# Rescheduling the end of the five-sweep graph kernel: an earlier post in sweep 3, an earlier own-scale, and a last row closed and stored in two halves

A Trainium2 kernel in raw Bass, reviewed for correctness before it was run.

## The reference

~~~python
import numpy as np
import jax
import jax.numpy as jnp
def _softmax(x, axis=-1):
    return jax.nn.softmax(x, axis=axis)
def _gelu(x):
    return jax.nn.gelu(x, approximate=True)
def _silu(x):
    return jax.nn.silu(x)
def _sigmoid(x):
    return jax.nn.sigmoid(x)
def _layernorm(x, axis=-1, eps=1e-05):
    m = jnp.mean(x, axis=axis, keepdims=True)
    v = jnp.var(x, axis=axis, keepdims=True)
    return (x - m) / jnp.sqrt(v + eps)
def _scatter_add(tgt, idx, src, axis=0):
    return tgt.at[idx].add(src)
def _segment_sum(src, seg, n):
    return jax.ops.segment_sum(src, seg, n)
kernel_name = 'mk_adj_preln_d4_adj_r2_058dcc'
def setup_inputs(seed: int=0):
    np.random.seed(seed)
    _w = jnp.asarray
    def _rec_inputs():
        import jax
        import jax.numpy as jnp
        _gk = jax.random.key(seed)
        x = -0.000929 + 1 * jax.random.normal(jax.random.fold_in(_gk, 1), (8192, 64), jnp.float32)
        _a = jax.random.bernoulli(jax.random.fold_in(_gk, 2), 0.00195312, (8192, 8192))
        _a = jnp.logical_or(_a, jnp.eye(8192, dtype=bool))
        _af = _a.astype(jnp.float32)
        _af = _af * jax.random.uniform(jax.random.fold_in(_gk, 3), (8192, 8192), jnp.float32, 0.05, 1)
        adj = _af
        return (x, adj)
    x, adj = _rec_inputs()
    def _L0_gnn_setup():
        import jax, jax.numpy as jnp
        import numpy as np
        HOP = 2
        N = 8192
        HIDDEN = 64
        key = jax.random.key(seed)
        k1, k2, k3 = jax.random.split(key, 3)
        user_embs = jax.random.normal(k1, (N, HIDDEN), dtype=jnp.float32)
        adj = jax.random.uniform(k2, (N, N), dtype=jnp.float32)
        limit = float(np.sqrt(6.0 / (2 * HIDDEN + HIDDEN)))
        W = jax.random.uniform(k3, (HOP, 2 * HIDDEN, HIDDEN), dtype=jnp.float32, minval=-limit, maxval=limit)
        return {'user_embs': user_embs, 'adj': adj, 'W': W}
    _L0_gnn_all = _L0_gnn_setup()
    _L0_gnn_in = {k: v for k, v in _L0_gnn_all.items() if k in ('W',)}
    del _L0_gnn_all
    def _L1_gnn_setup():
        import jax, jax.numpy as jnp
        import numpy as np
        N = 8192
        IN_F = 64
        OUT_F = 64
        key = jax.random.key(seed)
        k_x, k_adj, k_w = jax.random.split(key, 3)
        x = jax.random.normal(k_x, (N, IN_F), dtype=jnp.float32)
        adj = jax.random.uniform(k_adj, (N, N), dtype=jnp.float32)
        std = float(np.sqrt(2.0 / (IN_F + OUT_F)))
        weight = jax.random.normal(k_w, (IN_F, OUT_F), dtype=jnp.float32) * std
        bias = jnp.zeros((OUT_F,), dtype=jnp.float32)
        return {'x': x, 'adj': adj, 'weight': weight, 'bias': bias}
    _L1_gnn_all = _L1_gnn_setup()
    _L1_gnn_in = {k: v for k, v in _L1_gnn_all.items() if k in ('weight', 'bias')}
    del _L1_gnn_all
    def _L2_gnn_setup():
        import jax, jax.numpy as jnp
        import numpy as np
        P_DROP = 0.1
        key = jax.random.key(seed)
        k1, k2, k3 = jax.random.split(key, 3)
        N, D = (8192, 64)
        x = jax.random.normal(k1, (N, D), dtype=jnp.float32)
        adj = jax.random.uniform(k2, (N, N), dtype=jnp.float32)
        u = jax.random.uniform(k3, (N, D), dtype=jnp.float32)
        return {'x': x, 'adj': adj, 'u': u}
    _L2_gnn_all = _L2_gnn_setup()
    _L2_gnn_in = {k: v for k, v in _L2_gnn_all.items() if k in ('u',)}
    del _L2_gnn_all
    def _L3_gnn_setup():
        import jax, jax.numpy as jnp
        import numpy as np
        N = 8192
        F = 64
        O = 64
        key = jax.random.key(seed)
        k1, k2, k3 = jax.random.split(key, 3)
        features = jax.random.normal(k1, (N, F), dtype=jnp.float32)
        adj = jax.random.uniform(k2, (N, N), dtype=jnp.float32)
        W = jax.random.normal(k3, (O, 2 * F), dtype=jnp.float32)
        return {'features': features, 'adj': adj, 'W': W}
    _L3_gnn_all = _L3_gnn_setup()
    _L3_gnn_in = {k: v for k, v in _L3_gnn_all.items() if k in ('W',)}
    del _L3_gnn_all
    return {'x': x, 'adj': adj, 'L0_gnn_W': _L0_gnn_in['W'], 'L1_gnn_weight': _L1_gnn_in['weight'], 'L1_gnn_bias': _L1_gnn_in['bias'], 'L2_gnn_u': _L2_gnn_in['u'], 'L3_gnn_W': _L3_gnn_in['W']}
def reference(x, adj, L0_gnn_W, L1_gnn_weight, L1_gnn_bias, L2_gnn_u, L3_gnn_W):
    import jax
    import jax.numpy as jnp
    def _L0_gnn_ref(user_embs, adj, W):
        import jax, jax.numpy as jnp
        import numpy as np
        HOP = 2
        N = 8192
        HIDDEN = 64
        x = user_embs
        for k in range(HOP):
            agg = adj @ x
            x = jnp.tanh(jnp.concatenate([agg, x], axis=1) @ W[k])
        return x
    def _L1_gnn_ref(x, adj, weight, bias):
        import jax, jax.numpy as jnp
        import numpy as np
        N = 8192
        IN_F = 64
        OUT_F = 64
        support = jnp.matmul(x, weight)
        output = jnp.matmul(adj, support)
        return output + bias
    def _L2_gnn_ref(x, adj, u):
        import jax, jax.numpy as jnp
        import numpy as np
        P_DROP = 0.1
        keep = (u >= P_DROP).astype(x.dtype)
        x_drop = x * keep / (1.0 - P_DROP)
        return jnp.matmul(adj, x_drop)
    def _L3_gnn_ref(features, adj, W):
        import jax, jax.numpy as jnp
        import numpy as np
        N = 8192
        F = 64
        O = 64
        deg = jnp.sum(adj, axis=1, keepdims=True)
        neigh = adj @ features / (deg + 1.0)
        data = jnp.concatenate([features, neigh], axis=-1)
        return data @ W.T
    h = jnp.maximum(_layernorm(x, axis=-1), 0.0)
    x = x + _L0_gnn_ref(h, adj, L0_gnn_W)
    h = jnp.maximum(_layernorm(x, axis=-1), 0.0)
    x = x + _L1_gnn_ref(h, adj, L1_gnn_weight, L1_gnn_bias)
    h = jnp.maximum(_layernorm(x, axis=-1), 0.0)
    x = x + _L2_gnn_ref(h, adj, L2_gnn_u)
    h = jnp.maximum(_layernorm(x, axis=-1), 0.0)
    x = x + _L3_gnn_ref(h, adj, L3_gnn_W)
    return x
_drawn_inputs = setup_inputs
def setup_inputs(seed=0):
    import zlib
    import numpy as np
    out = dict(_drawn_inputs(seed))
    spreads = {'L1_gnn_bias': (0.0, 0.444)}
    factors = {}
    for name, (base, spread) in spreads.items():
        noise = np.random.default_rng([zlib.crc32(name.encode()), seed]).standard_normal(out[name].shape)
        drawn = base * np.exp(spread * noise) if base else spread * noise
        out[name] = jnp.asarray(drawn.astype(out[name].dtype))
    for name, factor in factors.items():
        out[name] = (out[name] * factor).astype(out[name].dtype)
    return out
~~~

## The kernel before

This version passed the check below.

Parts that the change does not touch are left out, as marked.

~~~python
import concourse.bass as bass
from concourse import mybir
from contextlib import ExitStack
N = 8192
F = 64
P = 128
BLOCK = 512
NB = N // BLOCK
TPB = BLOCK // P
SQUARE = 32
QUARTERS = P // SQUARE
SQUARES = BLOCK // SQUARE
HALF = BLOCK // 2
NT = N // P
SWEEPS = 5
GROUP = 4
NGROUPS = NT // GROUP
X_LOADS = ((0, 0, 4), (1, 4, 8), (3, 8, 16))
RING = 8
HELD = 3
KEPT = (14, 15)
FILL_UP = {2: (6, 7, 8, 9, 10, 11, 12, 13), 4: (7, 8, 9, 10, 11, 12, 13)}
FILLS = {2: (1, 1, 3, 1, 1, 1), 4: (3, 1, 2, 1, 0, 0)}
FILL_DOWN = (1, 3, 4, 5, 6, 2, 7, 8, 9)
RETAINED = tuple((NB - 1, j) for j in range(HELD))
FILL_LAST = tuple((NB - 1, j) for j in (1, 2, 3, 4, NB - 1))
DEGREES_LATER = (0, 1, 2, 3, 4, 5, 6, 7, 8)
DEGREES_AT = 10
DEGREES_BELOW_EARLY = (1, 2)
FILL_HELD = (1, 2)
SHARE = 1.0
TOGETHER = 2
READY_AT = 4
EPS = 1e-5
P_DROP = 0.1
WITH_OWN_OPERAND = (1, 2, 5)
FIRST_CONSTS = 2
LATER_CONSTS = 6
CONSTS_AT = 3
# ... lines 40 to 51 left out
ROWS = [Row(r) for r in range(SWEEPS * NB)]
ROW_OF = {(row.sweep, row.i): row for row in ROWS}
# ... lines 54 to 56 left out
def make_plan():
    plan, count = [], [0]
    def extend(steps):
        for step in steps:
            if callable(step):
# ... lines 62 to 77 left out
    def early(i, js):
        blocks(ROW_OF[1, i], js, "early")
        plan.append(("added_both", plan[-1][1]))
    def row_of(row, post_at, hoisted=False, between=None):
        n_single = 0 if hoisted else len(row.single)
        total = n_single + len(row.double)
# ... lines 84 to 105 left out
    def upwards(sweep, between=None):
# ... lines 107 to 132 left out
        for i in range(NB - 2, -1, -1):
            row = ROW_OF[sweep, i]
            if i >= NB - 4:
                plan.append(("first", row))
                turning = [("turn", row)] if row.own else []
                if i == NB - 2:
                    plan.extend(turning)
                if i < NB - 2 and fills[NB - i]:
                    takings = fill_with(fills[NB - i], False)
                    plan.append(("post", ROWS[row.r - 1]))
                    plan.extend(takings)
                    plan.extend(turning)
                    if i == NB - 3:
                        fill_with(fills[NB - i + 1])
                    blocks(row, row.double, "double")
                else:
                    blocks(row, row.double, "double", {1: [("post", ROWS[row.r - 1])] if i < NB - 2 else []})
                plan.append(("doubles", row))
            else:
                row_of(row, 1, between=between)
    def downwards(row):
        if row.i >= 1 and row.i - 1 not in FILL_UP[row.sweep + 1] and row.i - 1 not in KEPT:
            late(row.sweep + 1, row.i - 1, [row.i - 1])
    for row in ROWS[:NB]:
        groups = [(k, [row.i - 1]) for k in range(row.i + 2, NB)] if row.i else []
        at_first = min(1, len(row.single) - 1)
        begin = 3 if row.i == 1 else 2
        starts = [min(begin + c, len(row.single) - 1) for c in range(len(groups))]
        for n, j in enumerate(row.single):
            plan.append(("block", Block(count[0], row, j, "single", n == 0, n == len(row.single) - 1)))
            count[0] += 1
            if n == (at_first if row.r else NB // 2):
                if row.r:
                    plan.append(("post", ROWS[row.r - 1]))
                plan.append(("turn", row))
            for start, (k, js) in zip(starts, groups):
                if start == n:
# ... lines 170 to 175 left out
    upwards(2)
    first, second, third = ROWS[2 * NB: 2 * NB + 3]
    fill = [*FILL_DOWN]
    late(3, fill[0], [fill[0]])
    plan.append(("post", ROWS[2 * NB - 1]))
    takings = [late(3, i, [i], False) for i in fill[1:4]]
    plan.extend(takings[:2])
    blocks(first, first.single, "single")
    plan.append(("first", first))
    plan.extend(takings[2:])
    taking = late(3, fill[4], [fill[4]], False)
    plan.append(("post", first))
    plan.append(taking)
    for i in fill[5:8]:
        late(3, i, [i])
    blocks(second, second.double, "double")
    plan.append(("doubles", second))
    downwards(second)
    plan.append(("post", second))
    blocks(third, third.double[:1], "double")
    late(3, fill[8], [fill[8]])
    blocks(third, third.double[1:], "double")
    plan.append(("doubles", third))
    downwards(third)
    for row in ROWS[2 * NB + 3: 3 * NB]:
        row_of(row, 1)
        downwards(row)
    open_blocks = {i: [*range(i, -1, -1)] for i in range(NB)}
    due = [0.0]
    unturned = [*ROWS[4 * NB:]]
    def of_sweep_5(i, n):
        done = i + 1 if n >= READY_AT else i + 2
        def some():
            due[0] += 1 / SHARE
            ready = {k: [j for j in js if j >= done and (k, j) not in FILL_LAST] for k, js in open_blocks.items()}
            while due[0] >= TOGETHER and any(ready.values()):
                k = max(ready, key=lambda k: (min(len(ready[k]), TOGETHER), max([0, *ready[k]]), k))
                js = ready.pop(k)[:TOGETHER]
                due[0] -= len(js)
                open_blocks[k] = [j for j in open_blocks[k] if j not in js]
                late(SWEEPS, k, js)
        def own():
            if i < DEGREES_AT and n in (3, 5) and unturned and unturned[0].i >= done:
                plan.append(("turn", unturned.pop(0)))
        return [some, own]
    upwards(4, of_sweep_5)
    unposted = [ROWS[4 * NB - 1]]
    for row in ROWS[4 * NB:]:
        row.single = open_blocks[row.i]
        steps = []
        if row.i == NB - 1 or row.i == NB - 2 or row.i % 2:
            steps = [("post", of) for of in unposted]
            unposted = []
        unposted.append(row)
        if len(row.single) == 1:
            blocks(row, row.single, "single")
            plan.append(("first", row))
            plan.extend(steps)
        else:
            blocks(row, row.single, "single", {1: steps})
            plan.append(("first", row))
        if row.i == 9:
            plan.extend(("turn", of) for of in unturned)
        if row.i == 5:
            plan.extend(("turn_rest", of) for of in unturned)
    for row in unposted:
        plan.append(("post", row))
    return plan
PLAN = make_plan()
BLOCKS = [block for what, block in PLAN if what == "block"]
ADDED = [last for what, last in PLAN if what in ("added", "added_both")]
DEGREE_BLOCKS = [
    b for b in BLOCKS
    if b.row.sweep == 1 and b.kind == "single" and (b.row.i not in DEGREES_LATER or b.j == b.row.i)
    or b.row.sweep == 1 and b.kind == "double" and b.row.i in DEGREES_BELOW_EARLY
    or b.row.sweep == 2 and b.kind == "double" and b.row.i in DEGREES_LATER
    or b.row.sweep == 3 and b.kind == "double" and b.row.i not in DEGREES_BELOW_EARLY]
DEGREE_GROUPS = len({b.row.r for b in DEGREE_BLOCKS})
PARTS = 3
def degree_part(row):
    return row.sweep - 1
class Load:
    def __init__(self, place, slot, turn, first):
        self.place, self.slot, self.turn, self.uses = place, slot, turn, [first]
def make_loads():
    loads, of, kept, held, retained, turns = [], [], {}, {}, {}, {}
    for b in BLOCKS:
        i, j = b.row.i, b.j
        if i == j and i in KEPT and i in kept:
            load = kept[i]
            load.uses.append(b)
        elif i == j and b.kind == "late" and b.row.sweep < SWEEPS and i in held:
            load = held.pop(i)
            load.uses.append(b)
        elif (i, j) in retained:
            load = retained[i, j]
            load.uses.append(b)
        else:
            place = "ring"
            if i == j and i in KEPT:
                place = "kept"
            elif i == j and (b.kind == "single" and b.row.sweep in (1, 3) and i not in FILL_UP[b.row.sweep + 1]
                             or b.kind == "late" and b.row.sweep == 3 and i in FILL_HELD):
                place = "held"
            elif b.row.sweep == 3 and (i, j) in RETAINED:
                place = "held"
            n = turns[place] = turns.get(place, -1) + 1
# ... lines 283 to 285 left out
            if place == "kept":
                kept[i] = load
            elif place == "held" and i == j:
                held[i] = load
            elif place == "held":
                retained[i, j] = load
        of.append(load)
    return loads, of
LOADS, LOAD_OF = make_loads()
def used(row, kind):
    return next(b.number for b in BLOCKS if b.row is row and b.kind == kind and b.last) + 1
def rows_with_doubles(r):
    return sum(bool(row.double) for row in ROWS[: r + 1])
def rows_with_first(r):
    return sum(bool(row.single or not row.double) for row in ROWS[: r + 1])
def turned_by_tensor(row):
    return row.sweep == 2 and row.i == NB - 1
def closed_by_tensor(row):
    return row.sweep != 4 or row.i > NB - 4
def posts(r):
    return sum(closed_by_tensor(row) for row in ROWS[: r + 1])
def rows_turned_back(r):
# ... lines 308 to 314 left out
SPARE = [("spare", 0), ("spare", 1)]
SINGLE = [("single_acc", 0), ("single_acc", 1)]
IDLE_FOR = 24
# ... lines 318 to 348 left out
PLACE_OF, USED_BEFORE = make_places()
# ... lines 350 to 365 left out
FRESH, HELD_OVER = make_begun()
def gnn_kernel(nc, adj, x, w_both, w_own, bias, u, identity, ones, out):
    f32 = mybir.dt.float32
    ALU = mybir.AluOpType
    ACT = mybir.ActivationFunctionType
    ctx = ExitStack()
    with ctx:
        def sb(name, shape):
            return ctx.enter_context(nc.sbuf_tensor(name, shape, f32))
        def bank(name):
            return ctx.enter_context(nc.psum_tensor(name, [P, BLOCK], f32))
        def sem(name):
            return ctx.enter_context(nc.semaphore(name))
# ... lines 379 to 382 left out
        partial = sb("partial", [P, NB, BLOCK])
        resid = sb("resid", [P, NT, F])
        w_stack = sb("w_stack", [P, SWEEPS, F])
        bias_sb = sb("bias_sb", [P, F])
        ident = sb("ident", [P, P])
# ... lines 388 to 409 left out
        spare = [bank(f"spare{i}") for i in range(2)]
        banks = {"spare": spare, "single_acc": single_acc}
        def bank_of(key):
            name, n = PLACE_OF[key]
            return banks[name][n]
        places = {"ring": ring, "held": held, "kept": kept}
        loaded = {"ring": [sem(f"ring_loaded{i}") for i in range(RING)],
                  "held": [sem(f"held_loaded{i}") for i in range(HELD)],
                  "kept": [sem(f"kept_loaded{i}") for i in range(len(KEPT))]}
        x_loaded = [sem(f"x_loaded{i}") for i in range(len(X_LOADS))]
        first_consts = sem("first_consts")
        later_consts = sem("later_consts")
        u_loaded = [sem(f"u_loaded{i}") for i in range(2)]
        out_stored = [sem(f"out_stored{i}") for i in range(2)]
        eps_set = sem("eps_set")
        blocks_used = sem("blocks_used")
        turned = sem("turned")
        posted = sem("posted")
        turned_back = sem("turned_back")
        deg_summed = sem("deg_summed")
        deg_turned = sem("deg_turned")
        fold_made = sem("fold_made")
        deg_squared = sem("deg_squared")
        deg_cleared = sem("deg_cleared")
        step = sem("step")
        deg_added = sem("deg_added")
        deg_folded = sem("deg_folded")
        first_taken = sem("first_taken")
        partial_added = sem("partial_added")
        added_taken = sem("added_taken")
        sums_ready = sem("sums_ready")
        natural_taken = sem("natural_taken")
        deg_taken = sem("deg_taken")
        var_ready = sem("var_ready")
        first_ready = sem("first_ready")
        norm_ready = sem("norm_ready")
        partial_saved = sem("partial_saved")
# ... lines 447 to 452 left out
        def data_of(b):
            load = LOAD_OF[b.number]
            return places[load.place][:, load.slot, :]
        def wait_loaded(wait_ge, b):
            load = LOAD_OF[b.number]
            wait_ge(loaded[load.place][load.slot], 16 * (load.turn + 1))
        def wait_saved(wait_ge, r):
            first = rows_with_doubles(min(r, NB - 1))
# ... lines 461 to 470 left out
        def wait_operand(wait_ge, sweep, j):
            if sweep == 1:
                wait_ge(first_ready, j * TPB // GROUP + 1)
            elif sweep == 2:
                wait_ge(tanh_ready, ROW_OF[1, j].r + 1)
            else:
                wait_ge(norm_ready, ROW_OF[sweep - 1, j].r + 1 - NB)
        def tiles(i):
            return slice(i * TPB, (i + 1) * TPB)
        def half_of(half):
            return slice(half * F, (half + 1) * F)
        def nodes_of(half):
            return slice(half * HALF, (half + 1) * HALF)
        block = ctx.enter_context(nc.Block())
        @block.sync
        def _(sp):
            last_in = {}
            for n, load in enumerate(LOADS):
                b = load.uses[0]
                for piece, (at, first, end) in enumerate(X_LOADS):
                    if at == n:
                        cut = slice(first * GROUP, end * GROUP)
                        sp.dma_start(resid[:, cut, :], x[:, cut, :]).then_inc(x_loaded[piece], 16)
                old = last_in.get((load.place, load.slot))
                if old:
# ... lines 496 to 499 left out
                sp.dma_start(places[load.place][:, load.slot, :], adj[b.row.i, b.j])\
                    .then_inc(loaded[load.place][load.slot], 16)
        @block.gpsimd
        def _(pool):
# ... lines 504 to 510 left out
        def _(pe):
# ... lines 512 to 530 left out
            def wait_place(key):
                for what, of in USED_BEFORE[key]:
                    if what == "added":
                        wait_new(added_taken, ADDED.index(of) + 1)
                    elif what == "turn":
                        wait_new(own_ready, rows_with_own(of.r))
                    elif what == "single":
                        wait_new(first_taken, rows_with_first(of.r))
                    else:
                        wait_new(deg_taken, 1)
# ... lines 541 to 554 left out
            def early_or_late(b):
                if b.first:
                    wait_place(b.number)
                    group_bank[0] = bank_of(b.number)
                return (two_products if b.kind == "early" else one_product)(b, group_bank[0])
            def turn(row):
                wait_new(later_consts, 16 * LATER_CONSTS)
                wait_operand(wait_new, row.sweep, row.i)
                wait_place(("turn", row.r))
                acc = bank_of(("turn", row.r))
                for k in range(2):
                    for h in range(2):
                        t = 2 * h + k
                        last = nc.tensor.matmul(acc[half_of(h), k * P:(k + 1) * P], operand[:, row.i * TPB + t, half_of(row.half)], ident[:, :], start=True, stop=True)
                last.then_inc(turned, 1)
            def post(row):
                if row.double:
                    wait_new(sums_ready, rows_with_doubles(row.r))
                else:
                    wait_new(first_taken, rows_with_first(row.r))
                if row.sweep == 1:
                    wait_new(first_consts, 16 * FIRST_CONSTS)
                else:
                    wait_new(later_consts, 16 * LATER_CONSTS)
                if turned_by_tensor(row):
                    wait_new(own_ready, rows_with_own(row.r))
                elif row.own:
                    wait_new(squares_ready, rows_in_squares(row.r))
                if row.r >= 2:
                    before = ROWS[row.r - 2]
                    if before.sweep <= 2:
                        wait_new(tanh_ready, before.r + 1)
                    else:
                        wait_new(natural_taken, before.r + 1 - 2 * NB)
                acc = natural[row.r % 2]
                stacked = partial[:, row.i, :] if row.sweep == SWEEPS else stack[:, row.r % 2, :]
                for t in range(TPB):
                    for c in range(2):
                        nodes = slice(t * P + c * F, t * P + (c + 1) * F)
                        last = nc.tensor.matmul(acc[half_of(c), t * F:(t + 1) * F], stacked[:, nodes],
                                                w_stack[:, row.sweep - 1, :], start=True, stop=True)
                last.then_inc(posted, 1)
            def degrees(row):
                wait_new(fold_made, 1)
                wait_new(deg_cleared, 1)
                wait_new(deg_squared, DEGREE_GROUPS)
                wait_place(("degree", row.r))
                acc = bank_of(("degree", row.r))
                for part in range(PARTS):
                    last = nc.tensor.matmul(acc[:, 0:NB * SQUARES], fold_sb[:, :],
                                            deg_quarter[:, part].rearrange("p i b -> p (i b)"), start=part == 0, stop=part == PARTS - 1)
                last.then_inc(deg_summed, 1)
            for what, of in PLAN:
                if what == "block":
                    wait_operand(wait_new, of.row.sweep, of.j)
                    if of.kind in ("double", "early"):
# ... lines 611 to 613 left out
                    multiply[of.kind](of).then_inc(blocks_used, 1)
                elif what == "turn" and turned_by_tensor(of):
                    turn(of)
                elif what == "post" and closed_by_tensor(of):
                    post(of)
                elif what == "degree":
                    degrees(of)
        @block.scalar
        def _(act):
            deviations = [0]
            def deviation(n, slot):
                deviations[0] += 1
                act.wait_ge(var_ready, deviations[0])
                nc.scalar.activation(sd[:, slot, 0:n], moments[:, slot, 0:n, 1], ACT.Sqrt, bias=eps[:, 0:1]).then_inc(sd_ready, 1)
            def scale_own(row):
                wait_operand(act.wait_ge, row.sweep, row.i)
                act.wait_ge(deg_taken, 1)
                if row.r >= (SWEEPS - 1) * NB + 2:
                    act.wait_ge(squares_ready, rows_in_squares(row.r - 2))
                for t in range(TPB):
                    last = nc.scalar.activation(scaled[:, row.r % 2, t], operand[:, row.i * TPB + t, half_of(row.half)],
                                                ACT.Copy, scale=deg_plus[:, row.i, t:t + 1])
                last.then_inc(own_scaled, 1)
            act.wait_ge(eps_set, 1)
            for g in range(2):
                deviation(GROUP, g % 2)
            act.wait_ge(weights_cleared, 1)
            upper, lower = half_of(0), half_of(1)
            act.dma_start(w_stack[upper, 0, :], w_both[upper, 0, :]).then_inc(first_consts, 16)
            act.dma_start(w_stack[lower, 0, :], w_own[upper, 0, :]).then_inc(first_consts, 16)
            def load_constants():
                act.dma_start(w_stack[upper, 2:SWEEPS:2, :], w_both[upper, 2:SWEEPS:2, :]).then_inc(later_consts, 16)
                act.dma_start(w_stack[upper, 1, :], w_own[lower, 0, :]).then_inc(later_consts, 16)
                act.dma_start(w_stack[lower, 1:4:2, :], w_both[lower, 1:4:2, :]).then_inc(later_consts, 16)
                act.dma_start(w_stack[lower, 4, :], w_own[lower, 1, :]).then_inc(later_consts, 16)
                for to, of in ((bias_sb, bias), (ident, identity)):
                    act.dma_start(to[:], of[:]).then_inc(later_consts, 16)
            for g in range(2, NGROUPS):
                deviation(GROUP, g % 2)
            for what, row in PLAN:
                if what in ("block", "added", "added_both"):
                    continue
                slot = row.r % 2
                if what == "doubles" and row.sweep > 1:
                    act.wait_ge(blocks_used, used(row, "double"))
                    other = half_of(1 - row.half)
                    nc.scalar.copy(partial[other, row.i, :], double_acc[slot][other, :]).then_inc(partial_saved, 1)
                elif what == "turn" and row.sweep == SWEEPS:
                    scale_own(row)
                elif what == "turn" and turned_by_tensor(row):
                    act.wait_ge(turned, rows_with_own(row.r))
                    got = bank_of(("turn", row.r))
                    for h in range(2):
                        last = nc.scalar.copy(stack[half_of(1 - row.half), slot, nodes_of(h)], got[half_of(h), 0:HALF])
                    last.then_inc(own_ready, 1)
                elif what == "post":
                    if row.r == CONSTS_AT:
                        load_constants()
                    if row.sweep <= 2:
                        act.wait_ge(posted, posts(row.r))
                        got = natural[slot][:, 0:TPB * F].rearrange("p (t f) -> p t f", t=TPB)
                        to = operand[:, tiles(row.i), F:2 * F] if row.sweep == 1 else tanh_out[:, slot]
                        nc.scalar.activation(to, got, ACT.Tanh).then_inc(tanh_ready, 1)
                    if row.sweep in (2, 3, 4):
                        deviation(TPB, 0)
                    if row.sweep == SWEEPS:
                        act.wait_ge(natural_taken, row.r + 1 - 2 * NB)
                        act.dma_start(out[:, tiles(row.i), :], resid[:, tiles(row.i), :]).then_inc(out_stored[slot], 16)
            for s in out_stored:
                act.wait_ge(s, 16 * NB // 2)
        @block.vector
        def _(dve):
            steps = [0]
            def link(instruction):
                steps[0] += 1
                instruction.then_inc(step, 1)
                dve.wait_ge(step, steps[0])
            norms = [0]
            def variances(values, n, slot):
                for t in range(n):
                    last = nc.vector.bn_stats(stats[:, slot, t, :], values[:, t, :])
                link(last)
                for t in range(n):
                    last = nc.vector.bn_aggr(moments[:, slot, t, :], stats[:, slot, t, :])
                last.then_inc(var_ready, 1)
            def normalize(values, n, slot):
                norms[0] += 1
                dve.wait_ge(sd_ready, norms[0])
                link(nc.vector.reciprocal(rsd[:, 0:n], sd[:, slot, 0:n]))
                for t in range(n):
                    last = nc.vector.tensor_scalar(centred[:, t, :], values[:, t, :], moments[:, slot, t, 0:1],
                                                   rsd[:, t:t + 1], ALU.subtract, ALU.mult)
                link(last)
            def first_variances(g):
                dve.wait_ge(x_loaded[next(n for n, (_, _, end) in enumerate(X_LOADS) if g < end)], 16)
                variances(resid[:, g * GROUP:(g + 1) * GROUP, :], GROUP, g % 2)
            def first_operand(g):
                if g + 1 < NGROUPS:
                    first_variances(g + 1)
                cut = slice(g * GROUP, (g + 1) * GROUP)
                normalize(resid[:, cut, :], GROUP, g % 2)
                nc.vector.tensor_scalar_max(operand[:, cut, 0:F], centred[:, :, :], 0.0).then_inc(first_ready, 1)
            def make_folding():
# ... lines 717 to 722 left out
            def add_degrees(n, b):
                acc, data = deg_part[:, :], data_of(b)
                fresh = n == 0 or DEGREE_BLOCKS[n - 1].row is not b.row
                if fresh and n:
                    dve.wait_ge(deg_squared, folds[0])
# ... lines 728 to 734 left out
                dve.wait_ge(deg_added, n + 1)
                if n + 1 == len(DEGREE_BLOCKS) or DEGREE_BLOCKS[n + 1].row is not b.row:
                    folds[0] += 1
                    nc.vector.tensor_tensor(acc[:, 0:BLOCK], acc[:, 0:BLOCK], acc[:, BLOCK:], ALU.add)\
# ... lines 739 to 751 left out
            def turn_in_squares(row, features=range(F // SQUARE)):
                if row.sweep == SWEEPS:
                    dve.wait_ge(own_scaled, row.r + 1 - (SWEEPS - 1) * NB)
                    before = ROW_OF[SWEEPS - 1, row.i]
                    dve.wait_ge(*((sums_ready, rows_with_doubles(before.r)) if before.double else (first_taken, rows_with_first(before.r))))
                    own, stacked = scaled[:, row.r % 2], partial[:, row.i, :]
                else:
# ... lines 759 to 762 left out
                for c in features:
                    at = (1 - row.half) * F + c * SQUARE
                    to = stacked[at:at + SQUARE, :].rearrange("p (t n) -> p t n", t=TPB)
                    for q in range(QUARTERS):
                        part = slice(q * SQUARE, (q + 1) * SQUARE)
                        last = nc.vector.transpose(to[:, :, part], own[part, :, c * SQUARE:(c + 1) * SQUARE])
                if F // SQUARE - 1 in features:
                    last.then_inc(squares_ready, 1)
            def wait_stack(row):
                if closed_by_tensor(ROWS[row.r - 2]):
                    dve.wait_ge(posted, posts(row.r - 2))
                else:
                    dve.wait_ge(turned_back, rows_turned_back(row.r - 2))
            def turn_back(row):
                dve.wait_ge(sums_ready, rows_with_doubles(row.r))
                for c in range(F // SQUARE):
                    at = row.half * F + c * SQUARE
                    sums = stack[at:at + SQUARE, row.r % 2, :].rearrange("p (t n) -> p t n", t=TPB)
                    for q in range(QUARTERS):
                        part = slice(q * SQUARE, (q + 1) * SQUARE)
                        last = nc.vector.transpose(by_node[part, :, c * SQUARE:(c + 1) * SQUARE], sums[:, :, part])
                last.then_inc(turned_back, 1)
                dve.wait_ge(turned_back, rows_turned_back(row.r))
            def take_first(row):
                if row.double and not row.single:
                    return
                if 2 <= row.r < (SWEEPS - 1) * NB:
                    wait_stack(row)
                part = half_of(row.half)
                stacked = partial[part, row.i, :] if row.sweep == SWEEPS else stack[part, row.r % 2, :]
                if row.single:
                    dve.wait_ge(blocks_used, used(row, "single"))
                wait_partial(dve.wait_ge, row)
                if added_to(row):
                    dve.wait_ge(added_taken, added_to(row))
                if not row.single:
                    last = nc.vector.tensor_copy(stacked, partial[part, row.i, :])
                else:
                    got = single_acc[row.r % 2]
                    for h in range(2):
                        to = stacked[:, nodes_of(h)]
                        if HELD_OVER[row.r]:
                            last = nc.vector.tensor_tensor(to, got[half_of(h), 0:HALF], partial[part, row.i, nodes_of(h)], ALU.add)
                        else:
                            last = nc.vector.tensor_copy(to, got[half_of(h), 0:HALF])
                last.then_inc(first_taken, 1)
            def take_doubles(row):
                part, other = half_of(row.half), half_of(1 - row.half)
                got = double_acc[row.r % 2]
                if row.single:
                    dve.wait_ge(blocks_used, used(row, "double"))
                    dve.wait_ge(first_taken, rows_with_first(row.r))
                    before = stack[part, row.r % 2, :]
                else:
                    wait_stack(row)
                    wait_partial(dve.wait_ge, row)
                    if added_to(row):
                        dve.wait_ge(added_taken, added_to(row))
                    dve.wait_ge(blocks_used, used(row, "double"))
                    before = partial[part, row.i, :]
# ... lines 823 to 844 left out
            def take_degrees(row):
# ... lines 846 to 848 left out
                for q in range(QUARTERS):
                    part = slice(q * SQUARE, (q + 1) * SQUARE)
                    last = nc.vector.tensor_scalar_add(deg_plus[part], got[part, :, :, q], 1.0)
                last.then_inc(deg_taken, 1)
                dve.wait_ge(deg_taken, 1)
                link(nc.vector.reciprocal(rdeg[:, :], deg_plus[:, :, :].rearrange("p i t -> p (i t)")))
            def finish(row):
                slot, k = row.r % 2, row.r % NB
                got = natural[slot][:, 0:TPB * F].rearrange("p (t f) -> p t f", t=TPB)
                value = resid[:, tiles(row.i), :]
                if row.sweep == 2:
                    dve.wait_ge(tanh_ready, row.r + 1)
                    link(nc.vector.tensor_tensor(value, value, tanh_out[:, slot], ALU.add))
                if row.sweep == 3:
                    dve.wait_ge(u_loaded[slot], 16 * (k // 2 + 1))
                    dve.wait_ge(later_consts, 16 * LATER_CONSTS)
                    nc.vector.tensor_scalar(keep[:, :, :], u_in[:, slot], P_DROP, 1.0 / (1.0 - P_DROP),
                                            ALU.is_ge, ALU.mult)
                    with_bias = bias_sb[:, :].unsqueeze(1).to_broadcast([P, TPB, F])
                    link(nc.vector.tensor_tensor(value, value, with_bias, ALU.add))
                if not closed_by_tensor(row):
                    turn_back(row)
                    got = by_node[:, :, :]
                if row.sweep in (3, 4):
                    if closed_by_tensor(row):
                        dve.wait_ge(posted, posts(row.r))
                    nc.vector.tensor_tensor(value, got, value, ALU.add).then_inc(natural_taken, 1)
                    dve.wait_ge(natural_taken, row.r + 1 - 2 * NB)
                if row.sweep in (2, 4):
                    variances(value, TPB, 0)
                    normalize(value, TPB, 0)
                    nc.vector.tensor_scalar_max(operand[:, tiles(row.i), 0:F], centred[:, 0:TPB, :], 0.0)\
                        .then_inc(norm_ready, 1)
                if row.sweep == 3:
                    variances(value, TPB, 0)
                    normalize(value, TPB, 0)
                    nc.vector.scalar_tensor_tensor(operand[:, tiles(row.i), F:2 * F], centred[:, 0:TPB, :], 0.0,
                                                   keep[:, :, :], ALU.max, ALU.mult).then_inc(norm_ready, 1)
                if row.sweep == SWEEPS:
                    dve.wait_ge(posted, posts(row.r))
                    for t in range(TPB):
                        at = row.i * TPB + t
                        last = nc.vector.scalar_tensor_tensor(value[:, t, :], got[:, t, :], rdeg[:, at:at + 1],
                                                              value[:, t, :], ALU.mult, ALU.add)
                    last.then_inc(natural_taken, 1)
            nc.vector.memset(eps[:, :], EPS).then_inc(eps_set, 1)
            first_variances(0)
            for g in range(NGROUPS):
                first_operand(g)
            count = 0
            for what, of in PLAN:
                if what == "block":
                    if of in DEGREE_BLOCKS:
                        add_degrees(DEGREE_BLOCKS.index(of), of)
                elif what == "turn" and not turned_by_tensor(of):
                    turn_in_squares(of, range(F // SQUARE - 1) if of is ROWS[-1] else range(F // SQUARE))
                elif what == "turn_rest":
                    turn_in_squares(of, range(F // SQUARE - 1, F // SQUARE))
                elif what == "first":
                    take_first(of)
                    if of.r == 2 * NB:
                        make_folding()
                elif what == "doubles":
                    take_doubles(of)
                elif what == "added":
                    take_added(of, count)
                    count += 1
                elif what == "added_both":
                    take_both(of, count)
                    count += 1
                elif what == "post" and of.sweep > 1:
                    finish(of)
                elif what == "degree":
                    take_degrees(of)
def kernel(x, adj, L0_gnn_W, L1_gnn_weight, L1_gnn_bias, L2_gnn_u, L3_gnn_W):
# ... lines 924 to 945 left out
    aps = {name: nc.dram_tensor("in_" + name, a.shape, mybir.dt.float32, kind="ExternalInput").ap()
           for name, a in arrays.items()}
    aps["out"] = nc.dram_tensor("out_rows", (P, NT, F), mybir.dt.float32, kind="ExternalOutput").ap()
# ... lines 949 to 953 left out
~~~

## The change

The change shortens the tail of the last sweep. The last row's final sums, its closing product, the residual update and the output store are each split into two halves of two tiles, with `half_taken`, `half_posted` and `half_done` passing the first half on while the second is still being made. ScalarE scales the last row's own features at a new `"scale"` step after row 13 instead of at the `"turn"` step. One row of sweep 3 also posts its predecessor one block earlier.

~~~diff
--- before.py
+++ after.py
@@ -197,9 +197,9 @@
     blocks(third, third.double[1:], "double")
     plan.append(("doubles", third))
     downwards(third)
     for row in ROWS[2 * NB + 3: 3 * NB]:
-        row_of(row, 1)
+        row_of(row, 1 if row.i > 3 else 0)
         downwards(row)
     open_blocks = {i: [*range(i, -1, -1)] for i in range(NB)}
     due = [0.0]
     unturned = [*ROWS[4 * NB:]]
@@ -233,8 +233,10 @@
             plan.extend(steps)
         else:
             blocks(row, row.single, "single", {1: steps})
             plan.append(("first", row))
+        if row.i == 13:
+            plan.extend(("scale", of) for of in unturned)
         if row.i == 9:
             plan.extend(("turn", of) for of in unturned)
         if row.i == 5:
             plan.extend(("turn_rest", of) for of in unturned)
@@ -424,8 +426,11 @@
         eps_set = sem("eps_set")
         blocks_used = sem("blocks_used")
         turned = sem("turned")
         posted = sem("posted")
+        half_taken = sem("half_taken")
+        half_posted = sem("half_posted")
+        half_done = sem("half_done")
         turned_back = sem("turned_back")
         deg_summed = sem("deg_summed")
         deg_turned = sem("deg_turned")
         fold_made = sem("fold_made")
@@ -570,9 +575,12 @@
             def post(row):
                 if row.double:
                     wait_new(sums_ready, rows_with_doubles(row.r))
                 else:
-                    wait_new(first_taken, rows_with_first(row.r))
+                    if row is ROWS[-1]:
+                        wait_new(half_taken, 1)
+                    else:
+                        wait_new(first_taken, rows_with_first(row.r))
                 if row.sweep == 1:
                     wait_new(first_consts, 16 * FIRST_CONSTS)
                 else:
                     wait_new(later_consts, 16 * LATER_CONSTS)
@@ -588,8 +596,11 @@
                         wait_new(natural_taken, before.r + 1 - 2 * NB)
                 acc = natural[row.r % 2]
                 stacked = partial[:, row.i, :] if row.sweep == SWEEPS else stack[:, row.r % 2, :]
                 for t in range(TPB):
+                    if row is ROWS[-1] and t == TPB // 2:
+                        last.then_inc(half_posted, 1)
+                        wait_new(first_taken, rows_with_first(row.r))
                     for c in range(2):
                         nodes = slice(t * P + c * F, t * P + (c + 1) * F)
                         last = nc.tensor.matmul(acc[half_of(c), t * F:(t + 1) * F], stacked[:, nodes],
                                                 w_stack[:, row.sweep - 1, :], start=True, stop=True)
@@ -657,9 +668,9 @@
                 if what == "doubles" and row.sweep > 1:
                     act.wait_ge(blocks_used, used(row, "double"))
                     other = half_of(1 - row.half)
                     nc.scalar.copy(partial[other, row.i, :], double_acc[slot][other, :]).then_inc(partial_saved, 1)
-                elif what == "turn" and row.sweep == SWEEPS:
+                elif what == "scale" or what == "turn" and row.sweep == SWEEPS and row is not ROWS[-1]:
                     scale_own(row)
                 elif what == "turn" and turned_by_tensor(row):
                     act.wait_ge(turned, rows_with_own(row.r))
                     got = bank_of(("turn", row.r))
@@ -676,12 +687,20 @@
                         nc.scalar.activation(to, got, ACT.Tanh).then_inc(tanh_ready, 1)
                     if row.sweep in (2, 3, 4):
                         deviation(TPB, 0)
                     if row.sweep == SWEEPS:
+                        if row is ROWS[-1]:
+                            act.wait_ge(half_done, 1)
+                            first = slice(row.i * TPB, row.i * TPB + TPB // 2)
+                            act.dma_start(out[:, first, :], resid[:, first, :]).then_inc(out_stored[slot], 16)
+                            act.wait_ge(natural_taken, row.r + 1 - 2 * NB)
+                            rest = slice(row.i * TPB + TPB // 2, (row.i + 1) * TPB)
+                            act.dma_start(out[:, rest, :], resid[:, rest, :]).then_inc(out_stored[slot], 16)
+                            continue
                         act.wait_ge(natural_taken, row.r + 1 - 2 * NB)
                         act.dma_start(out[:, tiles(row.i), :], resid[:, tiles(row.i), :]).then_inc(out_stored[slot], 16)
-            for s in out_stored:
-                act.wait_ge(s, 16 * NB // 2)
+            for slot in range(2):
+                act.wait_ge(out_stored[slot], 16 * (NB // 2 + slot))
         @block.vector
         def _(dve):
             steps = [0]
             def link(instruction):
@@ -800,8 +819,10 @@
                 else:
                     got = single_acc[row.r % 2]
                     for h in range(2):
                         to = stacked[:, nodes_of(h)]
+                        if row is ROWS[-1] and h == 1:
+                            last.then_inc(half_taken, 1)
                         if HELD_OVER[row.r]:
                             last = nc.vector.tensor_tensor(to, got[half_of(h), 0:HALF], partial[part, row.i, nodes_of(h)], ALU.add)
                         else:
                             last = nc.vector.tensor_copy(to, got[half_of(h), 0:HALF])
@@ -884,10 +905,16 @@
                     normalize(value, TPB, 0)
                     nc.vector.scalar_tensor_tensor(operand[:, tiles(row.i), F:2 * F], centred[:, 0:TPB, :], 0.0,
                                                    keep[:, :, :], ALU.max, ALU.mult).then_inc(norm_ready, 1)
                 if row.sweep == SWEEPS:
-                    dve.wait_ge(posted, posts(row.r))
+                    if row is ROWS[-1]:
+                        dve.wait_ge(half_posted, 1)
+                    else:
+                        dve.wait_ge(posted, posts(row.r))
                     for t in range(TPB):
+                        if row is ROWS[-1] and t == TPB // 2:
+                            last.then_inc(half_done, 1)
+                            dve.wait_ge(posted, posts(row.r))
                         at = row.i * TPB + t
                         last = nc.vector.scalar_tensor_tensor(value[:, t, :], got[:, t, :], rdeg[:, at:at + 1],
                                                               value[:, t, :], ALU.mult, ALU.add)
                     last.then_inc(natural_taken, 1)
~~~

## The check

The check is the build for the chip, then a run in the instruction-level simulator with its race detector on. The run must end, and the outputs must be finite and agree with the reference within bounds. The ways it can end:

A. it passes
B. a data race: two accesses to the same memory (SBUF, PSUM or DRAM) that nothing orders, a PSUM bank conflict among them
C. a semaphore race: a wait that different increments can meet, or an increment or clear that is not ordered with a wait and can change what the wait sees
D. deadlock or hang: instructions wait on each other for ever, whether the build finds the cycle, the simulator stops, or the run times out
E. NaN or inf turns up in an output or on the way
F. wrong values: finite, but they differ from the reference by more than the check allows
G. a read of memory that was never written or still holds another tile's data, or an access out of bounds
H. the build refuses the kernel: no space, an operand or instruction that the hardware rules do not allow, or a check of the builder such as low-precision accumulation
I. the chip stops the program with an error

## The review, before the run

**Row order and `"scale"`.** Sweep 5 runs from row 15 down to row 0, so `ROWS[-1]` is r = 79, i = 0, slot 1. `own()` pops a row only if `unturned[0].i >= done`, and `done` is at least 1 in sweep 4, so row 0 always stays. Each `i` below 10 offers two chances, enough to pop rows 15 to 1. `unturned` is therefore `[ROWS[-1]]`.
- `"scale"` runs once, and `row is not ROWS[-1]` skips the old scaling. `own_scaled` still ends at 16, the value the turn waits for.
- The step waits for `norm_ready` 48, given by `finish(ROWS[63])`, which is posted at row 15, before row 13. No cycle.
- `scaled[:, 1]` was last read for row 77. `rows_in_squares(row.r - 2)` covers that read, and row 78 uses slot 0. Safe.
- The visible TensorE and VectorE loops ignore `"scale"`. `make_places` is not shown, but `"turn_rest"` was already a kind of that sort.

**`row_of(row, 1 if row.i > 3 else 0)`.** The loop covers i = 3 to 15, so only i = 3 changes. `post(ROWS[34])` moves up by one block. It needs `sums_ready` from `("doubles", third)`, which is already in the plan. TensorE, ScalarE and VectorE follow the same list, so this wait does not point forwards. The body of `row_of` is not shown.

**SBUF handover, `half_taken`.** VectorE writes nodes 0 to 255 at h = 0 and 256 to 511 at h = 1. TensorE tiles t = 0, 1 read columns 0 to 255 of `partial[:, 0, :]`, and tiles 2, 3 read the rest after `wait_new(first_taken, ...)`. The own half is covered by `squares_ready`. The bytes are disjoint and ordered.

**Output.** `half_done` is raised by the t = 1 update, before the store of tiles 0 and 1. The second store waits for `natural_taken` 48. VectorE meanwhile writes only tiles 2 and 3 of `resid`. `out_stored[0]` receives 8 × 16 = 128 and `out_stored[1]` receives 9 × 16 = 144. The waits `16 * (NB // 2 + slot)` are 128 and 144. Each is the full total, so no partial count can satisfy it.

**Increments.** `half_taken`, `half_posted` and `half_done` are each raised once, on an instruction that carries no other increment, and each is waited for at 1. `posted` is still raised once for row 79. No deadlock: `take_first` for row 79 needs only the last block and earlier steps, and VectorE gives `first_taken` before it reaches `finish`.

**PSUM, `natural[1]`: least trusted.** The tensor is `[P, BLOCK]` in fp32, 512 × 4 = 2048 bytes, exactly one bank. All four tiles lie in columns 0 to 255 of it. After t = 1, TensorE does `last.then_inc(half_posted, 1)`, waits for `first_taken`, and writes t = 2, 3 into columns 128 to 255 on all partitions.

VectorE, once past `dve.wait_ge(half_posted, 1)`, reads `got[:, 0, :]` and `got[:, 1, :]` from columns 0 to 127 of the same bank and the same quadrants. The `posted` wait comes only at t = 2. `first_taken` was raised by `take_first`, before those reads, so it does not hold TensorE back. No edge in either direction joins the second-half matmuls to the first-half reads.

The Trainium skill's page "PSUM — Partial Sum Buffer" says that two engines in one bank and quadrant at once collide even on disjoint columns. The previous version waited for the whole `posted` first. Its concurrent readers of `double_acc` used different partition halves.

`finish` of row 78 runs before these reads and may give TensorE time to finish. That is timing and not a dependency. A rough estimate has post(79) and finish(78) ending at about the same time. A byte-granular detector would not object, and that is the main route to a pass.

**Numerics and initialisation.** The arithmetic and its order within each element are unchanged. Each read half was written before its semaphore was raised. `start=True` for later tiles clears accumulation bits and not data.

Chances: A 0.29, B 0.62, C 0.02, D 0.02, E 0.01, F 0.01, G 0.01, H 0.01, I 0.01.

Forecast: B

## The result

The version failed with a data race.

~~~text
PsumBankConflict: PSUM bank conflict (core 0): DVE READ(natural1) and the earlier PE WRITE(natural1) both use PSUM bank 5, partitions 0-31, and nothing orders them: the earlier instruction is PE instruction #6942 and engine DVE is only synchronized with PE instructions through #6939. Two engines may not access one 2048-byte PSUM bank within the same 32-partition quadrant at the same time, reads included and whether or not their bytes overlap (here partitions 0-63 on PE and 0-127 on DVE): the bank is one single-ported RAM per partition and the hardware does not arbitrate. On trn2 the NEFF runs to completion and NRT reports TRAINIUM_NC_ERROR_TYPE_PSUM_COLLISION (NRT_EXEC_COMPLETED_WITH_ERR, code 1004), a colliding read can return corrupted data and a colliding Activation or DVE write is mostly dropped; measured for every pairing of a PE write, an Activation read or write and a DVE read or write in one block, clean across quadrants and across banks. Order the two with a semaphore wait, or put them on different banks. (neuron-cc's scheduler fences such pairs, in a pass concourse does not run; Tile serializes the accesses to each PSUM bank.)
Prior Instruction I-10150 :  PE Matmult out=[dt.float32@natural1_set+192:[[512, 64], [1, 64]]] in=[dt.float32@w_stack_set+256:[[320, 128], [1, 64]], dt.float32@partial_set+384:[[8192, 128], [1, 64]]] start_tensor_calc=True stop_tensor_calc=True tile_size=(128, 64) tile_position=(0, 0) 
Current Instruction I-15449 : DVE TensorScalarPtr wait:S[half_posted]>=1 out=[dt.float32@resid_set:[[4096, 128], [1, 64]]] in=[dt.float32@natural1_set:[[512, 128], [1, 64]], dt.float32@rdeg_set:[[64, 128], [1, 1]], dt.float32@resid_set:[[4096, 128], [1, 64]]] op0=AluOpType.mult reverse0=False op1=AluOpType.add reverse1=False apply_transpose=False is_tensor_scalar_addr=False is_scalar_tensor_tensor=True is_tensor_tensor_scan=False negate_second_output=False 
~~~

## The repair

A later version passed the same check. Against the failing version:

~~~diff
--- before.py
+++ after.py
@@ -594,18 +594,19 @@
                         wait_new(tanh_ready, before.r + 1)
                     else:
                         wait_new(natural_taken, before.r + 1 - 2 * NB)
                 acc = natural[row.r % 2]
                 stacked = partial[:, row.i, :] if row.sweep == SWEEPS else stack[:, row.r % 2, :]
                 for t in range(TPB):
                     if row is ROWS[-1] and t == TPB // 2:
                         last.then_inc(half_posted, 1)
                         wait_new(first_taken, rows_with_first(row.r))
+                        acc = double_acc[0]
                     for c in range(2):
                         nodes = slice(t * P + c * F, t * P + (c + 1) * F)
                         last = nc.tensor.matmul(acc[half_of(c), t * F:(t + 1) * F], stacked[:, nodes],
                                                 w_stack[:, row.sweep - 1, :], start=True, stop=True)
                 last.then_inc(posted, 1)
             def degrees(row):
                 wait_new(fold_made, 1)
                 wait_new(deg_cleared, 1)
                 wait_new(deg_squared, DEGREE_GROUPS)
@@ -908,18 +909,19 @@
                 if row.sweep == SWEEPS:
                     if row is ROWS[-1]:
                         dve.wait_ge(half_posted, 1)
                     else:
                         dve.wait_ge(posted, posts(row.r))
                     for t in range(TPB):
                         if row is ROWS[-1] and t == TPB // 2:
                             last.then_inc(half_done, 1)
                             dve.wait_ge(posted, posts(row.r))
+                            got = double_acc[0][:, 0:TPB * F].rearrange("p (t f) -> p t f", t=TPB)
                         at = row.i * TPB + t
                         last = nc.vector.scalar_tensor_tensor(value[:, t, :], got[:, t, :], rdeg[:, at:at + 1],
                                                               value[:, t, :], ALU.mult, ALU.add)
                     last.then_inc(natural_taken, 1)
             nc.vector.memset(eps[:, :], EPS).then_inc(eps_set, 1)
             first_variances(0)
             for g in range(NGROUPS):
                 first_operand(g)
             count = 0
~~~

## Which parts matter

Each of these was run through the same check:

- only the part of the repair at lines 603 to 603 (from `for c in range(2):`) of the failing version: gave wrong values ("output 0 (8192, 64): relative error 5.415e-02 (under 2e-2 is asked for); farthest at (361, 4): 67.18097686767578 for 21.02703094482422")
- only the part of the repair at lines 917 to 917 (from `at = row.i * TPB + t`) of the failing version: failed with a data race, as before

## Why

The fault is in how row 79 is closed. In `post`, TensorE raises `half_posted` after tile 1 and goes on writing the same bank:

`if row is ROWS[-1] and t == TPB // 2:`
`last.then_inc(half_posted, 1)`
`wait_new(first_taken, rows_with_first(row.r))`

`acc` stays `natural[row.r % 2]`, which is `natural[1]`. In `finish`, VectorE passes `dve.wait_ge(half_posted, 1)` and reads `got[:, 0, :]` and `got[:, 1, :]` from that bank. It waits for `posted` only at t = 2.

The tool message fits this trip exactly.
- The VectorE instruction waits for `half_posted`, reads `natural1_set` at offset 0 and writes `resid_set` at offset 0. That is i = 0, t = 0.
- The TensorE write goes to `natural1_set+192` and reads `partial_set+384` and `w_stack_set+256`. 192 = 3 × 64, 384 = 3 × 128 + 0 × 64 and 256 = 4 × 64, so it is sweep 5, t = 3, c = 0.
- `post` issues two matmuls per tile. The one carrying `half_posted` is the fourth (t = 1, c = 1) and the reported write is the seventh. The gap of three agrees with #6939 and #6942, if only matmuls are numbered in that stretch.

The columns are disjoint: 0 to 63 are read and 192 to 255 are written. `natural1` is 512 fp32 columns, which is one 2048-byte bank, and both accesses include partitions 0 to 31. The rule goes by bank and quadrant.

No edge exists in either direction. `half_posted` covers TensorE only up to t = 1. The `first_taken` wait before t = 2 is met by `take_first`, which VectorE finishes before `finish` starts.

The repair moves tiles 2 and 3 to another bank. On TensorE it adds `acc = double_acc[0]` after the `first_taken` wait. On VectorE it adds `got = double_acc[0][:, 0:TPB * F].rearrange("p (t f) -> p t f", t=TPB)` after the `posted` wait. TensorE then never writes `natural[1]` while its first half is being read, and VectorE reads tiles 2 and 3 from `double_acc[0]` after `posted`. This cures the fault, because the two engines no longer share a bank during the overlap.

The runs of parts separate the two lines.
- The VectorE line alone fails with a data race, as before, because TensorE still writes `natural[1]`.
- The TensorE line alone gives wrong values and not a race, so it is the line that removes the conflict. VectorE then still takes tiles 2 and 3 from `natural[1]`. The last code shown to write those columns is the post of row 77 (i = 2), which also uses `natural[1]`, so the values are finite but belong to another row. The farthest error is at node 361. With nodes in tile order, 361 = 2 × 128 + 105 is tile 2 of block 0, which agrees.

The VectorE line is therefore needed for right values and does nothing for the race.

The `"scale"` step, the earlier post in sweep 3, `half_taken`, `half_done` and the `out_stored` totals have nothing to do with the fault. The repair leaves all of them alone and passes.

`double_acc[0]` is free at that point: the sweep-5 part of the plan issues no double blocks. The waits that order its last sweep-4 readers before the new matmuls are partly in lines left out, so the passing run is the evidence for them. Also not settled is why the message names t = 3 rather than t = 2.

## On a chip

It can do harm when the second-half matmuls and the first-half reads overlap in time. The Trainium skill's page "PSUM — Partial Sum Buffer" reports that a TensorE write and a VectorE read in one bank and quadrant raise `PSUM_COLLISION` even on disjoint columns, and that colliding reads mostly return wrong data. How often they would overlap in this kernel is not shown by any run.

## The review in hindsight

The review was right in both letter and place. The deciding step was to ask what holds TensorE back after the early signal: "`first_taken` was raised by `take_first`, before those reads, so it does not hold TensorE back." It also counted the tensor as exactly one bank and applied the rule by bank and quadrant instead of by column.

One weakness remains. It kept 0.29 for a pass, mainly on the ground that "A byte-granular detector would not object". The tool message shows the detector works per 2048-byte bank and 32-partition quadrant, reads included, so disjoint columns gave no protection.

The estimate that post(79) and finish(78) end "at about the same time" is given without its working. It was not needed either, since the review had already said that timing is not a dependency.

## What to carry to other kernels

When one wait on a PSUM result is split into an early and a late half, ask what the producer does after the early signal. If it goes on writing the same bank and quadrants while the consumer reads, the two conflict even on disjoint columns. Order the two with a wait, or put the second half in another bank after checking that the bank's earlier users, open accumulation groups included, are ordered before the new writes. When the bank changes, change the writer and the reader together: here the writer's line alone removed the race but left the reader on stale, finite values.
